# A change to a kernel

A Trainium2 kernel in Tile. Each change is traced through the code before it is run; then its result is given, and at the end why.

## The kernel

This version passes the check below. Parts that the changes do not touch are left out, as marked.

~~~python
from contextlib import ExitStack
import concourse.bass as bass
import concourse.tile as tile
from concourse import mybir
from concourse.bass import ds
from concourse.masks import make_identity
from concourse._compat import with_exitstack
F32 = mybir.dt.float32
BF16 = mybir.dt.bfloat16
I32 = mybir.dt.int32
U32 = mybir.dt.uint32
AF = mybir.ActivationFunctionType
ALU = mybir.AluOpType
AX = mybir.AxisListType
PSUM = bass.MemoryType.PSUM
DRAM = bass.MemoryType.DRAM
P = 128
LN_EPS = 1e-5
NORM_EPS = 1e-12
GRP = 4
COLS = 8
RUN = 32
SUB = 18
def n_chunks(items, bins):
    return (items + bins * (P - 1)) // P
@with_exitstack
def gps_kernel(ctx: ExitStack, tc: tile.TileContext, x, src, dst, ew, wqkvT, bqkv, wprojT, bproj,
               temp, gate_w, gate_b, wpack, b2, gamma, beta, out):
    nc = tc.nc
    N, C = x.shape
    H = temp.shape[1]
    D = C // H
    NE = gate_w.shape[1]
    ROW = wpack.shape[1]
    KC = C // P
    FF = next(f for f in range(P, 8192, P) if KC * f + (f // P) * C + f // P == ROW)
    NF = FF // P
    EP, EC = src.shape
    NT = (N + P - 1) // P
    CHM = n_chunks(2 * N, NE)
    SCALE = float(D) ** 0.25
    ND = D // 2 + 1
    NQ = ND * D
    FW = NQ + D + 1
    HH = P // D
    NF2 = H // HH
    FPC = P // D
    NJ = (ND - 1) // FPC
    MAIN = (ND - 1) * D
    TAIL = FW - MAIN
    KG0 = NF2 * TAIL
    KS0 = KG0 + NF2 * P
    HD = D // 2
    assert MAIN == 512 and NJ * FPC == ND - 1 and KS0 + NF2 <= 512
    NS = EC // COLS
    HC = COLS // 2
    LIST = SUB * P
    BROW = LIST + RUN
    NROW = 2 * NT * BROW + P * RUN
    assert EC == NS * COLS and NT <= 64 and EP < P and EP > 96 and N < 2 ** 13
    assert C == KC * P and HH * D == P and NF2 == KC and GRP * P == 512
    def rows_of(t):
        return min(P, N - t * P)
    groups = [list(range(g, min(g + GRP, NT))) for g in range(0, NT, GRP)]
    def rows_dma(eng, dram, sb, g, store):
        full = [t for t in g if rows_of(t) == P]
        if full:
            d = dram[full[0] * P:(full[-1] + 1) * P, :].rearrange("(t p) c -> p t c", p=P)
            s = sb[:, :len(full), :]
            eng.dma_start(d, s) if store else eng.dma_start(s, d)
        for t in g:
            r = rows_of(t)
            if r < P:
                d, s = dram[t * P:t * P + r, :], sb[:r, t - g[0], :]
                eng.dma_start(d, s) if store else eng.dma_start(s, d)
    const = ctx.enter_context(tc.tile_pool(name="const", bufs=1))
    dram = ctx.enter_context(tc.tile_pool(name="dram", bufs=1, space=DRAM))
    big = ctx.enter_context(tc.tile_pool(name="big", bufs=1))
    xn_d = dram.tile([N, C], F32, name="xn_d")
    xb_d = dram.tile([NT * P, C], F32, name="xb_d")
    es_d = [dram.tile([2 * NROW], F32, name=f"es{i}_d") for i in range(2)]
    ln_d = dram.tile([1 + NT * P, C], F32, name="ln_d")
    ys_d = dram.tile([1 + 2 * NT * P + P, C], F32, name="ys_d")
    WROW = ROW + C
    wp_d = dram.tile([NE * P, WROW], F32, name="wp_d")
    hold = big.tile([P, GRP * len(groups), C], F32, name="hold")
    acc = big.tile([P, NT, C], F32, name="acc")
    def early(o, dtype=F32):
        return acc.rearrange("p t c -> p (t c)")[:, o * EC:(o + 1) * EC].bitcast(dtype)
    srci, dstl, ewf, tmpi, lanf, dstf = (early(i, t) for i, t in enumerate((I32, I32, F32, I32, F32, F32)))
    nc.sync.dma_start(srci[:EP], src)
    nc.scalar.dma_start(dstl[:EP], dst)
    nc.scalar.dma_start(ewf[:EP], ew)
    ident = const.tile([P, P], F32, name="ident")
    make_identity(nc, ident)
    ones = const.tile([P, P], F32, name="ones")
    nc.vector.memset(ones, 1.0)
    before = const.tile([P, P], F32, name="before")
    nc.gpsimd.affine_select(out=before, in_=ones, pattern=[[1, P]], base=0, channel_multiplier=-1,
                            compare_op=ALU.is_gt, fill=0.0)
    iota = const.tile([P, P], F32, name="iota")
    nc.gpsimd.iota(iota, pattern=[[1, P]], base=0, channel_multiplier=0,
                   allow_small_or_imprecise_dtypes=True)
    pidx = const.tile([P, 1], F32, name="pidx")
    nc.gpsimd.iota(pidx, pattern=[[0, 1]], base=0, channel_multiplier=1,
                   allow_small_or_imprecise_dtypes=True)
    zeros = const.tile([P, 512], F32, name="zeros")
    nc.vector.memset(zeros, 0.0)
    wq = acc[:, NT - 2 * 3:, :].rearrange("p t c -> p (t c)").rearrange("p (k f) -> p k f", k=KC)
    bq = acc[:, NT - 3 * 3:NT - 2 * 3, :].rearrange("p t c -> p (t c)")
    nc.sync.dma_start(wq, wqkvT.rearrange("(k p) f -> p k f", p=P))
    wp = const.tile([P, KC, C], F32, name="wp")
    nc.sync.dma_start(wp, wprojT.rearrange("(k p) f -> p k f", p=P))
    gw = const.tile([P, KC, NE], F32, name="gw")
    nc.sync.dma_start(gw, gate_w.rearrange("(k p) f -> p k f", p=P))
    def row_bcast(v, n, name, t=None):
        if t is None:
            t = const.tile([P, n], F32, name=name)
        nc.sync.dma_start(t, bass.AP(tensor=v.tensor, offset=v.offset, ap=[[0, P], [1, n]]))
        return t
    row_bcast(bqkv, 3 * C, "bq", bq)
    bp = row_bcast(bproj, C, "bp")
    gb = row_bcast(gate_b, NE, "gb")
    gam = row_bcast(gamma, C, "gam")
    bet = row_bcast(beta, C, "bet")
    fac = const.tile([P, 2, H], F32, name="fac")
    nc.sync.dma_start(fac[:, 0], bass.AP(tensor=temp.tensor, offset=temp.offset, ap=[[0, P], [1, H]]))
    nc.vector.tensor_scalar(fac[:, 0], fac[:, 0], SCALE, None, op0=ALU.mult)
    nc.vector.memset(fac[:, 1], SCALE)
    eps = const.tile([P, 2, H], F32, name="eps")
    nc.vector.memset(eps[:, 0], NORM_EPS / SCALE)
    nc.vector.memset(eps[:, 1], NORM_EPS)
    NTE = NT + (-NT) % GRP
    ohall = const.tile([P, NTE, 2, NE], BF16, name="ohall")
    nc.gpsimd.memset(ohall, 0.0)
    rankm = const.tile([P, NT, 2], F32, name="rankm")
    nc.vector.memset(rankm, 0.0)
    top = const.tile([P, NT, 2], F32, name="top")
    nc.vector.memset(top, 0.0)
    WBUF = 4
    assert WBUF < CHM <= 512
    widx = const.tile([P, CHM], I32, name="widx")
    gidx = const.tile([P, CHM], I32, name="gidx")
    sidx = const.tile([P, CHM], I32, name="sidx")
    jidx = const.tile([P, CHM], F32, name="jidx")
    nc.gpsimd.iota(jidx, pattern=[[1, CHM]], base=0, channel_multiplier=0,
                   allow_small_or_imprecise_dtypes=True)
    entry = const.tile([P, 2 * NT], F32, name="entry")
    nc.gpsimd.iota(entry, pattern=[[1, 2 * NT]], base=1, channel_multiplier=2 * NT,
                   allow_small_or_imprecise_dtypes=True)
    spill = const.tile([P, 1], F32, name="spill")
    nc.gpsimd.iota(spill, pattern=[[0, 1]], base=1 + 2 * NT * P, channel_multiplier=1,
                   allow_small_or_imprecise_dtypes=True)
    beforeb = const.tile([P, P], BF16, name="beforeb")
    nc.vector.tensor_copy(beforeb, before)
    onesb = const.tile([P, P], BF16, name="onesb")
    nc.vector.memset(onesb, 1.0)
    ctr = const.tile([P, D + D], F32, name="ctr")
# ... lines 159 to 162 left out
    pair = const.tile([P, ND - 1, D], F32, name="pair")
    c0 = ctr[:, :]
    nc.vector.tensor_tensor(
        pair, bass.AP(tensor=c0.tensor, offset=c0.offset, ap=[c0.ap[0], [0, ND - 1], [1, D]]),
        bass.AP(tensor=c0.tensor, offset=c0.offset, ap=[c0.ap[0], [1, ND - 1], [1, D]]), op=ALU.add)
    nc.vector.tensor_copy(pair[:, 0, :], ctr[:, :D])
    pairf = pair.rearrange("p d i -> p (d i)")
    idv = ident.rearrange("p (h c) -> p h c", c=D)
    half = const.tile([P, HH, HD], F32, name="half")
    nc.vector.tensor_add(half, idv[:, :, :HD], idv[:, :, HD:])
    headof = const.tile([P, HH], F32, name="headof")
    nc.vector.tensor_reduce(headof, idv, AX.X, ALU.add)
    headof2 = const.tile([P, HH], F32, name="headof2")
    nc.vector.tensor_reduce(headof2, ident.rearrange("p (a h c) -> p h a c", h=HH, c=HD), AX.XY, ALU.add)
    blk1 = const.tile([P, HH, D], F32, name="blk1")
    nc.vector.tensor_copy(blk1, headof[:, :, None].to_broadcast([P, HH, D]))
    s4 = const.tile([P, 1], F32, name="s4")
    nc.vector.memset(s4, SCALE ** 4)
    qT = [hold[:, GRP * g:GRP * (g + 1), :].rearrange("p t c -> p (t c)")
          .rearrange("p (k n) -> p k n", k=KC) for g in range(len(groups))]
    wsq = const.tile([P, NF2, NJ, P], F32, name="wsq")
    wtl = const.tile([NF2 * HH * HD, NF2, P], F32, name="wtl")
    wlin = const.tile([P, NF2, P], F32, name="wlin")
    wden = const.tile([P, NF2, P], F32, name="wden")
    wcol = const.tile([P, 2, NF2], F32, name="wcol")
    def stats(mv, i, src_ap, r, pool):
        st = pool.tile([P, 6], F32, name="bst", bufs=3)
        nc.vector.bn_stats(st[:r], src_ap)
        nc.vector.bn_aggr(mv[:r, i, :], st[:r])
    def transposed(pool, ps_pool, src_ap, r, name, ps_name):
        ps = ps_pool.tile([P, KC, P], F32, name=ps_name)
        for k in range(KC):
            nc.tensor.transpose(ps[:, k, :r], src_ap[:, k * P:(k + 1) * P], ident[:r, :r])
        t = pool.tile([P, KC, P], F32, name=name, bufs=2)
        nc.scalar.copy(t[:, :, :r], ps[:, :, :r])
        return t
    def features(pool, ext, h0, r):
        f = pool.tile([P, HH, FW], F32, name="feat", tag="feat", bufs=2)
        e = ext[:r, h0:h0 + HH, :]
        nc.vector.tensor_tensor(
            bass.AP(tensor=f.tensor, offset=f.offset,
                    ap=[[f.ap[0][0], r], [FW, HH], [D, ND], [1, D]]),
            bass.AP(tensor=e.tensor, offset=e.offset,
                    ap=[e.ap[0], [e.ap[1][0], HH], [0, ND], [1, D]]),
            bass.AP(tensor=e.tensor, offset=e.offset,
                    ap=[e.ap[0], [e.ap[1][0], HH], [1, ND], [1, D]]),
            op=ALU.mult)
        nc.scalar.copy(f[:r, :, NQ:NQ + D], e[:, :, 0:D])
        nc.scalar.copy(f[:r, :, NQ + D:FW], ones[:r, :HH].rearrange("p (h o) -> p h o", o=1))
        return f
    nodes = ctx.enter_context(ExitStack())
    edge = nodes.enter_context(tc.tile_pool(name="edge", bufs=1))
    pgn = nodes.enter_context(tc.tile_pool(name="pgnn", bufs=1, space=PSUM))
    dsti = edge.tile([P, NT, SUB], I32, name="dsti")
    lane = edge.tile([P, NT, SUB], F32, name="lane")
    wedge = edge.tile([P, NT, SUB], F32, name="wedge")
    okf = edge.tile([P, 1], F32, name="okf")
    flag = edge.tile([1, 1], I32, name="flag")
    per = 2 * NROW // P
    assert NROW * 2 == per * P
    for e in es_d:
        v = e.rearrange("(p n) -> p n", p=P)
        for o in range(0, per, 2048):
            n = min(2048, per - o)
            z = bass.AP(tensor=zeros.tensor, offset=zeros.offset,
                        ap=[zeros.ap[0], [0, n // 512], [1, 512]]) if n % 512 == 0 else None
            if z is not None:
                nc.gpsimd.dma_start(v[:, o:o + n].rearrange("p (a b) -> p a b", b=512), z)
            else:
                for q in range(o, o + n, 512):
                    m = min(512, o + n - q)
                    nc.gpsimd.dma_start(v[:, q:q + m], zeros[:, :m])
    srt = ExitStack()
    sp = srt.enter_context(tc.tile_pool(name="sort", bufs=1))
    spp = srt.enter_context(tc.tile_pool(name="sort_p", bufs=1, space=PSUM))
    if rows_of(NT - 1) < P:
        nc.sync.dma_start(xb_d[N:NT * P, :], zeros[:NT * P - N, :C])
    nc.sync.dma_start(ln_d[0:1, :], zeros[:1, :C])
    if rows_of(NT - 1) < P:
        r0 = rows_of(NT - 1)
        nc.sync.dma_start(ln_d[1:, :].rearrange("(p t) c -> p t c", t=NT)[r0:, NT - 1, :],
                          zeros[:P - r0, :C])
    binf = sp.tile([P, EC], F32, name="binf")
    rec = sp.tile([P, EC, 2], F32, name="rec")
# ... lines 247 to 254 left out
    rank = sp.tile([P, EC], F32, name="rank")
    pick = sp.tile([P, NS + 1], BF16, name="pick")
    isrow = sp.tile([P, 1], F32, name="isrow")
    nc.vector.tensor_scalar(isrow, pidx, float(EP), None, op0=ALU.is_equal)
    nc.vector.tensor_copy(pick, isrow.to_broadcast([P, NS + 1]))
    live = sp.tile([P, 1], F32, name="live")
    base = sp.tile([P, 1], F32, name="base")
    upper = sp.tile([P, 1], F32, name="upper")
    spare = sp.tile([P, 1], F32, name="spare")
    nc.vector.tensor_scalar(upper, pidx, 64.0, None, op0=ALU.is_ge)
    nc.vector.scalar_tensor_tensor(spare, upper, -64.0, pidx, op0=ALU.mult, op1=ALU.add)
    nc.vector.tensor_scalar(live, spare, float(NT), None, op0=ALU.is_lt)
    nc.vector.scalar_tensor_tensor(base, upper, float(NT), spare, op0=ALU.mult, op1=ALU.add)
    nc.vector.tensor_scalar(base, base, float(BROW), None, op0=ALU.mult)
    nc.vector.tensor_scalar(spare, pidx, float(RUN), float(2 * NT * BROW), op0=ALU.mult, op1=ALU.add)
    nc.vector.tensor_sub(base, base, spare)
    nc.vector.tensor_mul(base, base, live)
    nc.vector.tensor_add(base, base, spare)
    nc.vector.tensor_scalar(base, base, 2.0, None, op0=ALU.mult)
    nc.vector.tensor_scalar(live, live, -2.0, None, op0=ALU.mult)
    nc.vector.scalar_tensor_tensor(base, live, -float(LIST), base, op0=ALU.mult, op1=ALU.add)
    room = sp.tile([P, 1], F32, name="room")
    nc.vector.memset(room, float(LIST))
    OHB = 5
    ohs, ohfs, crows = [], [], []
    for i in range(OHB):
        ohs.append(sp.tile([P, COLS * NT + 16], BF16, name=f"oh{i}"))
        ohfs.append(sp.tile([P, COLS * NT + 16], F32, name=f"ohf{i}"))
        crows.append(sp.tile([P, 2, 64], BF16, name=f"crow{i}"))
        nc.gpsimd.memset(ohfs[i], 0.0)
        nc.gpsimd.memset(crows[i], 0.0)
    cum = spp.tile([P, 512], F32, name="cum")
    nc.tensor.matmul(cum, ones, zeros, start=True, stop=False, skip_group_check=True)
    rks, crs, ros, runs, idxs = {}, {}, {}, {}, {}
    def hot(s):
        oh = ohs[s % OHB]
        nc.vector.tensor_tensor(
            oh[:EP, :COLS * NT].rearrange("p (c b) -> p c b", b=NT),
            iota[:EP, None, :NT].to_broadcast([EP, COLS, NT]),
            binf[:EP, s * COLS:(s + 1) * COLS, None].to_broadcast([EP, COLS, NT]), op=ALU.is_equal)
        rk = spp.tile([P, COLS, NT], F32, name="rk", bufs=2)
        ohc = oh[:EP, :COLS * NT].rearrange("p (c b) -> p c b", b=NT)
        nc.tensor.matmul(rk, beforeb[:EP, :], ohc, start=True, stop=False, skip_group_check=True)
        for h in range(2):
            c0 = h * HC
            for k in range(1, HC):
                nc.tensor.matmul(rk[:, c0 + k:c0 + HC, :], onesb[:EP, :], ohc[:, c0:c0 + HC - k, :],
                                 start=False, stop=k == HC - 1, skip_group_check=True)
        rks[s] = rk
    def cast(s):
        nc.scalar.copy(ohfs[s % OHB][:EP, :COLS * NT], ohs[s % OHB][:EP, :COLS * NT])
    def counts(s):
        crow = crows[s % OHB]
        nc.scalar.copy(crow[96:, :, :NT],
                       rks[s][96:].rearrange("p (h c) b -> p h c b", h=2)[:, :, HC - 1, :])
        for lo, h, o in ((0, 0, 1), (0, 1, 1), (64, 0, 0), (64, 1, 1)):
            nc.tensor.matmul(cum[lo:lo + 64, s + o:NS + 1], crow[96:, h, :], pick[96:, s + o:], start=False,
                             stop=False, skip_group_check=True)
    def place(s):
        rk, oh = rks.pop(s), ohs[s % OHB]
        prod = sp.tile([P, COLS, NT], F32, name="prod", bufs=2)
        nc.vector.tensor_tensor(prod[:EP], rk[:EP],
                                oh[:EP, :COLS * NT].rearrange("p (c b) -> p c b", b=NT), op=ALU.mult)
        rs = rank[:EP, s * COLS:(s + 1) * COLS]
        nc.vector.tensor_reduce(rs, prod[:EP], AX.X, ALU.add)
        ohr = sp.tile([P, COLS, RUN], F32, name="ohr", bufs=2)
        nc.vector.tensor_tensor(ohr[:EP], iota[:EP, None, :RUN].to_broadcast([EP, COLS, RUN]),
                                rs[:, :, None].to_broadcast([EP, COLS, RUN]), op=ALU.is_equal)
        cr = sp.tile([P, COLS, RUN, 2], F32, name="cr", bufs=3)
        nc.gpsimd.tensor_tensor(cr[:EP], ohr[:EP, :, :, None].to_broadcast([EP, COLS, RUN, 2]),
                                rec[:EP, s * COLS:(s + 1) * COLS, None, :]
                                .to_broadcast([EP, COLS, RUN, 2]), op=ALU.mult)
        crs[s] = cr
    def collect(s):
        cr, ohf = crs.pop(s), ohfs[s % OHB]
        ro = spp.tile([P, 2 * RUN], F32, name="ro", bufs=2)
        for c in range(HC):
            for h in range(2):
                k = h * HC + c
                nc.tensor.matmul(ro[64 * h:64 * h + 64], ohf[:EP, k * NT:k * NT + 64],
                                 cr[:EP, k].rearrange("p r f -> p (r f)"), start=c == 0, stop=c == HC - 1,
                                 skip_group_check=True)
        ros[s] = ro
    def evict(s):
        run = sp.tile([P, 2 * RUN], F32, name="run", bufs=4)
        nc.scalar.copy(run, ros.pop(s))
        idx = sp.tile([P, 1], I32, name="idx", bufs=4)
        left = sp.tile([P, 1], F32, name="left", bufs=4)
        nc.scalar.activation(left, cum[:, s:s + 1], AF.Relu, scale=-1.0, bias=room)
        nc.scalar.activation(idx, left, AF.Identity, scale=live, bias=base)
        runs[s], idxs[s] = run, idx
    def scatter(s):
        e = es_d[s % 2]
        nc.gpsimd.indirect_dma_start(
            out=e.rearrange("(n k) -> n k", k=2 * RUN),
            out_offset=bass.IndirectOffsetOnAxis(ap=idxs.pop(s), axis=1), in_=runs.pop(s), in_offset=None)
    lns = {}
    def norm_load(g):
        xg = sp.tile([P, GRP, C], F32, name="xl", bufs=3)
        rows_dma(nc.sync, x, xg, g, False)
        mv = sp.tile([P, GRP, 2], F32, name="mvl", bufs=3)
        if rows_of(g[-1]) < P:
            nc.vector.memset(mv, 1.0)
        lns[g[0]] = xg, mv
    def norm_stats(t):
        xg, mv = lns[t - t % GRP]
        stats(mv, t % GRP, xg[:rows_of(t), t % GRP, :], rows_of(t), sp)
    def norm_out(g):
# ... lines 363 to 365 left out
        std = sp.tile([P, GRP], F32, name="std", bufs=2)
# ... lines 367 to 371 left out
        nb = sp.tile([P, GRP], F32, name="nb", bufs=2)
        nc.vector.scalar_tensor_tensor(nb[:, :n], mv[:, :n, 0], -1.0, std[:, :n], op0=ALU.mult,
                                       op1=ALU.mult)
        xo = sp.tile([P, GRP, C], F32, name="xo", bufs=2)
# ... lines 376 to 382 left out
    def piece():
        while pieces:
            try:
                next(pieces[0])
                return
            except StopIteration:
                pieces.pop(0)
    with tc.manual_schedule():
# ... lines 391 to 416 left out
        bad = sp.tile([P, 2], F32, name="bad")
        nc.vector.memset(bad, 0.0)
        top1 = sp.tile([P, 1], F32, name="top1")
# ... lines 420 to 422 left out
        nbad = spp.tile([P, 2], F32, name="nbad")
# ... lines 424 to 428 left out
    gp = nodes.enter_context(tc.tile_pool(name="gnn", bufs=1))
    def unpack(b0, n):
        parts = []
        for e in es_d:
            for h in range(2):
                t = gp.tile([P, 7, SUB, 2], F32, name="part", bufs=4)
# ... lines 435 to 441 left out
        both = gp.tile([P, 7, SUB], I32, name="both", bufs=2)
# ... lines 443 to 447 left out
    CHE = NT * SUB
# ... lines 449 to 451 left out
    def fetch(j):
        b, o = divmod(j, SUB)
        m = gp.tile([P, C], F32, name="msg", bufs=10)
        nc.gpsimd.indirect_dma_start(
            out=m, out_offset=None, in_=xn_d,
            in_offset=bass.IndirectOffsetOnAxis(ap=dsti[:, b, o:o + 1], axis=0))
        s = gp.tile([P, P], F32, name="sel", bufs=10)
        nc.vector.tensor_scalar(s, iota, lane[:, b, o:o + 1], wedge[:, b, o:o + 1], op0=ALU.is_equal,
                                op1=ALU.mult)
        msgs[j] = m, s
    def seg(n, ahead=8):
        state["owed"] += n
        while state["owed"] > 0:
# ... lines 465 to 476 left out
            if o == 0:
                state["ps"] = pgn.tile([P, C], F32, name="agg")
# ... lines 479 to 485 left out
    work = sums.enter_context(tc.tile_pool(name="work1", bufs=2))
    pgs = ExitStack()
    pgm = pgs.enter_context(tc.tile_pool(name="pa", bufs=1, space=PSUM))
    gram = pgm.tile([P, NF2 + 1, 512], F32, name="gram")
# ... lines 490 to 493 left out
    def qkv_load(g):
        xa = work.tile([P, GRP, C], F32, name="xa", bufs=2)
        rows_dma(nc.sync, xn_d, xa, g, False)
        xas[g[0]] = xa
    def qkv(t):
# ... lines 499 to 502 left out
        o = pgm.tile([P, 2, 512], F32, name="qkv")
# ... lines 504 to 510 left out
    def gram_tile(t, n):
        r, gi, i = rows_of(t), t // GRP, t % GRP
        o = qkvs.pop(t)
        qk = work.tile([P, 2 * H, D], F32, name="qk")
        nc.vector.tensor_add(qk[:r].rearrange("p h d -> p (h d)"), o[:r, 0, :2 * C], bq[:r, :2 * C])
        sq = work.tile([P, 2 * H, D], F32, name="sq", bufs=1)
        nc.scalar.activation(sq[:r], qk[:r], AF.Square)
        vt = work.tile([P, C], F32, name="vt")
# ... lines 519 to 522 left out
        nrm = work.tile([P, 2 * H], F32, name="nrm")
# ... lines 524 to 529 left out
        ext = work.tile([P, H, D + D // 2], F32, name="ext")
        nc.vector.tensor_mul(ext[:r, :, :D], qk[:r, H:, :], nrm[:r, H:, None].to_broadcast([r, H, D]))
        nc.scalar.copy(ext[:r, :, D:], ext[:r, :, :D // 2])
        kn = work.tile([P, C], F32, name="kn")
        nc.scalar.copy(kn[:r].rearrange("p (h d) -> p h d", d=D), ext[:r, :, :D])
        qn = work.tile([P, H, D], F32, name="qn")
        nc.vector.tensor_mul(qn[:r], qk[:r, :H, :], nrm[:r, :H, None].to_broadcast([r, H, D]))
        last = t == NT - 1
        for hf in range(NF2):
            f = features(work, ext, hf * HH, r)
            if hf == 0:
                tp = pgm.tile([P, KC, P], F32, name="tp")
# ... lines 542 to 570 left out
    with tc.If(fv > 0):
        with tc.tile_pool(name="all", bufs=1) as ap_, tc.tile_pool(name="all_p", bufs=1, space=PSUM) as app:
            s0 = ap_.tile([P, EC], I32, name="s0")
            d0 = ap_.tile([P, EC], I32, name="d0")
            w0 = ap_.tile([P, EC], F32, name="w0")
            f0 = ap_.tile([P, EC], F32, name="f0")
# ... lines 577 to 580 left out
            fsum = ap_.tile([P, C], F32, name="fsum")
            fcol = ap_.tile([P, 2, COLS], F32, name="fcol")
            icol = ap_.tile([P, COLS], I32, name="icol")
            with tc.For_i(0, NT, 1) as fb:
                nc.sync.dma_start(fsum, xb_d[ds(fb * P, P), :])
                with tc.For_i(0, EC, COLS) as fc:
# ... lines 587 to 589 left out
                    fp_ = app.tile([P, C], F32, name="fp_")
                    for k in range(COLS):
                        fm = ap_.tile([P, C], F32, name="fm", bufs=2)
# ... lines 593 to 595 left out
                        fs = ap_.tile([P, P], F32, name="fs", bufs=2)
# ... lines 597 to 603 left out
    work = sums.enter_context(tc.tile_pool(name="workw", bufs=1))
    gsum = work.tile([P, NF2 + 1, 512], F32, name="gsum")
    nc.scalar.copy(gsum, gram)
    pgs.close()
    with tc.tile_pool(name="pw", bufs=2, space=PSUM) as pw:
        conv = work.tile([P, NJ, D], F32, name="conv", bufs=1)
        for j in range(NJ):
            ps = pw.tile([P, P], F32, name="wps")
# ... lines 612 to 614 left out
        convt = work.tile([D, D], F32, name="convt", bufs=1)
        nc.vector.tensor_add(convt, ctr[:D, :D], ctr[:D, HD:HD + D])
        nc.vector.tensor_scalar(convt, convt, -0.5, None, op0=ALU.mult)
        spread = work.tile([TAIL, 2 * P], F32, name="spread", bufs=1)
# ... lines 619 to 624 left out
        def masked(o, ps, by, f):
            n = o.shape[0]
            nc.vector.scalar_tensor_tensor(
                o.rearrange("p (h c) -> p h c", c=D), ps.rearrange("p (h c) -> p h c", c=D), f,
                by[:n, :, None].to_broadcast([n, HH, D]), op0=ALU.mult, op1=ALU.mult)
        for hf in range(NF2):
            gT = work.tile([P, NJ + 1, P], F32, name="gT", bufs=1)
            for j in range(NJ):
                ps = pw.tile([P, P], F32, name="wps")
                nc.tensor.transpose(ps, gsum[:, hf, j * P:(j + 1) * P], ident)
                nc.scalar.copy(gT[:, j, :], ps)
            ps = pw.tile([P, P], F32, name="wps")
# ... lines 637 to 639 left out
            ps = pw.tile([P, P], F32, name="wps")
# ... lines 641 to 644 left out
            ps = pw.tile([P, P], F32, name="wps")
            nc.tensor.matmul(ps, spread[:, :P], gT[:TAIL, NJ, :], start=True, stop=True)
            masked(wtl[:, hf, :], ps, headof2, 0.5 / N)
            ps = pw.tile([P, P], F32, name="wps")
# ... lines 649 to 658 left out
    work = mixs.enter_context(tc.tile_pool(name="work3", bufs=2))
    pb = mixs.enter_context(tc.tile_pool(name="pb", bufs=1, space=PSUM))
    xbs = {}
    def base_load(gi):
        if gi < len(groups):
            xg = work.tile([P, GRP, C], F32, name="xg", bufs=2)
            g = groups[gi]
            nc.sync.dma_start(xg[:, :len(g), :], xb_d[g[0] * P:(g[-1] + 1) * P, :]
                              .rearrange("(t p) c -> p t c", p=P))
            xbs[gi] = xg
    def square(ps, w):
        sq = work.tile([P, 512], F32, name="sqf", bufs=10)
        nc.scalar.activation(sq[:, :w], ps[:, :w], AF.Square)
        return sq
    def start_group(gi):
        g = groups[gi]
        w = sum(rows_of(t) for t in g)
        ps = pb.tile([P, 512], F32, name="fp", bufs=4)
        for hf in range(NF2):
            nc.tensor.matmul(ps[hf * HH * HD:(hf + 1) * HH * HD, :w], half.rearrange("p h c -> p (h c)"),
                             qT[gi][:, hf, :w], start=True, stop=True)
        return dict(gi=gi, g=g, w=w, q=qT[gi], tail=square(ps, w), qf={}, rec={}, y={},
                    oT=work.tile([P, KC, 512], F32, name="oT"))
    def sums_of(G, hf, j):
        w, out = G["w"], []
        for h in range(HH):
            ps = pb.tile([P, 512], F32, name="fp", bufs=4)
            nc.tensor.matmul(ps[:, :w], pairf[h * D:(h + 1) * D, j * P:(j + 1) * P],
                             G["q"][h * D:(h + 1) * D, hf, :w], start=True, stop=True)
            out.append(square(ps, w))
        return out
    def apply(G, hf, j, f):
        w = G["w"]
        if j == 0:
            y = G["y"][hf] = pb.tile([P, 512], F32, name="y")
            o = hf * HH * HD
            nc.tensor.matmul(y[:, :w], wlin[:, hf, :], G["q"][:, hf, :w], start=True, stop=False,
                             skip_group_check=True)
            nc.tensor.matmul(y[:, :w], wtl[o:o + HH * HD, hf, :], G["tail"][o:o + HH * HD, :w],
                             start=False, stop=False, skip_group_check=True)
        y = G["y"][hf]
        for h in range(HH):
            nc.tensor.matmul(y[h * D:(h + 1) * D, :w], wsq[:, hf, j, h * D:(h + 1) * D],
                             f[h][:, :w], start=False, stop=j == NJ - 1, skip_group_check=True)
        if j == NJ - 1:
            nc.vector.scalar_tensor_tensor(G["oT"][:, hf, :w], y[:, :w], wcol[:, 0, hf:hf + 1],
                                           G["rec"][hf][:, :w], op0=ALU.add, op1=ALU.mult)
    def forms(G, hf):
        w = G["w"]
        den = pb.tile([P, 512], F32, name="den")
        nc.tensor.matmul(den[:, :w], wden[:, hf, :], G["q"][:, hf, :w], start=True, stop=True)
        t = G["qf"][hf] = work.tile([P, 512], F32, name="qf")
        nc.vector.scalar_tensor_tensor(t[:, :w], den[:, :w], wcol[:, 1, hf:hf + 1],
                                       G["q"][:, hf, :w], op0=ALU.add, op1=ALU.mult)
    def inverse(G, hf):
        w = G["w"]
        den = pb.tile([P, 512], F32, name="den")
        nc.tensor.matmul(den[:, :w], blk1.rearrange("p h c -> p (h c)"), G["qf"][hf][:, :w], start=True,
                         stop=True)
        t = G["rec"][hf] = work.tile([P, 512], F32, name="rec")
        nc.scalar.activation(t[:, :w], den[:, :w], AF.Identity, bias=s4)
        for c in range(0, w, P):
            nc.vector.reciprocal(t[:, c:min(c + P, w)], t[:, c:min(c + P, w)])
    def project(G, i):
        t = G["g"][i]
        r, xg = rows_of(t), xbs[G["gi"]]
        pj = pb.tile([P, C], F32, name="pj", tag="den")
# ... lines 726 to 731 left out
        if i == 0:
            G["mv"] = work.tile([P, GRP, 2], F32, name="mv")
            if rows_of(G["g"][-1]) < P:
                nc.vector.memset(G["mv"], 1.0)
        nc.vector.tensor_add(hold[:r, t, :], hold[:r, t, :], acc[:r, t, :])
        stats(G["mv"], i, hold[:r, t, :], r, work)
    tots = [const.tile([P, NE], F32, name="tot0")]
    nc.vector.memset(tots[0], 0.0)
    def gate(G):
        g, n, mv = G["g"], len(G["g"]), G["mv"]
        rstd = work.tile([P, GRP], F32, name="rstd")
# ... lines 743 to 746 left out
        nb = work.tile([P, GRP], F32, name="nb")
        nc.vector.scalar_tensor_tensor(nb[:, :n], mv[:, :n, 0], -1.0, rstd[:, :n], op0=ALU.mult,
                                       op1=ALU.mult)
        i8 = work.tile([P, GRP, 8], U32, name="i8")
        def normed(i):
            r, t = rows_of(g[i]), g[i]
            nc.scalar.activation(acc[:r, t, :], hold[:r, t, :], AF.Identity, scale=rstd[:r, i:i + 1],
                                 bias=nb[:r, i:i + 1])
        yield
        normed(0)
        for i, t in enumerate(g):
            r = rows_of(t)
            yield
            tp = pb.tile([P, KC, P], F32, name="tp", tag="gt")
            for k in range(KC):
                nc.tensor.transpose(tp[:, k, :r], acc[:r, t, k * P:(k + 1) * P], ident[:r, :r])
            xT = work.tile([P, KC, P], F32, name="xT", bufs=1)
            nc.scalar.copy(xT[:, :, :r], tp[:, :, :r])
            if i + 1 < n:
                normed(i + 1)
            if i == n - 1:
                rows = ln_d[1:, :].rearrange("(p t) c -> p t c", t=NT)
                for p0, p1, a, b in [(0, P, 0, n)] if r == P else [(0, P, 0, n - 1), (0, r, n - 1, n)]:
                    if a < b:
                        nc.sync.dma_start(rows[p0:p1, g[a]:g[b - 1] + 1, :], acc[p0:p1, g[a]:g[b - 1] + 1, :])
            yield
            lg = pb.tile([P, NE], F32, name="lg", tag="gt")
            for k in range(KC):
                nc.tensor.matmul(lg[:r], xT[:, k, :r], gw[:, k, :], start=k == 0, stop=k == KC - 1)
            ls = work.tile([P, NE], F32, name="ls")
            nc.vector.tensor_add(ls[:r], lg[:r], gb[:r])
            m8 = work.tile([P, 8], F32, name="m8")
# ... lines 779 to 782 left out
        i2 = work.tile([P, GRP, 2], F32, name="i2")
        for a, b in [(0, n)] if rows_of(g[-1]) == P else [(0, n - 1), (n - 1, n)]:
            if a < b:
                r = rows_of(g[b - 1])
                nc.vector.tensor_copy(i2[:r, a:b, :], i8[:r, a:b, 0:2])
                nc.vector.tensor_tensor(
                    ohall[:r, g[a]:g[b - 1] + 1, :, :],
                    iota[:r, None, None, :NE].to_broadcast([r, b - a, 2, NE]),
                    i2[:r, a:b, :, None].to_broadcast([r, b - a, 2, NE]), op=ALU.is_equal)
        yield
        rk = pb.tile([P, 2 * GRP + 1, NE], F32, name="rk", tag="gt")
        oh = ohall.rearrange("p t k e -> p (t k) e")[:, 2 * g[0]:, :]
        m = 2 * n
        nc.tensor.matmul(rk[:, :m + 1, :], beforeb, oh[:, 0:m + 1, :], start=True, stop=False,
                         skip_group_check=True)
        for k in range(1, m + 1):
            nc.tensor.matmul(rk[:, k:m + 1, :], onesb, oh[:, 0:m + 1 - k, :], start=False, stop=k == m,
                             skip_group_check=True)
        rt = work.tile([P, 2 * GRP + 1, NE], F32, name="rt", bufs=1)
        yield
        tot = const.tile([P, NE], F32, name=f"tot{len(tots)}")
        nc.vector.tensor_tensor(rt[:, :m + 1, :], rk[:, :m + 1, :],
                                tots[-1][:, None, :].to_broadcast([P, m + 1, NE]), op=ALU.add)
        nc.vector.tensor_copy(tot, rt[:, m, :])
        tots.append(tot)
        nc.vector.tensor_tensor(rt[:, :m, :], rt[:, :m, :], oh[:, :m, :], op=ALU.mult)
        nc.vector.tensor_reduce(rankm[:, g[0]:g[-1] + 1, :].rearrange("p t k -> p (t k)"), rt[:, :m, :],
                                AX.X, ALU.add)
    gates = []
    def tick():
        while gates:
            try:
                next(gates[0])
                return True
            except StopIteration:
                gates.pop(0)
        return False
    with tc.manual_schedule():
        base_load(0)
        state["dve"] = True
        prev = last = None
        for gi in range(len(groups)):
            G = start_group(gi)
            for hf in range(NF2):
                for j in range(NJ):
# ... lines 828 to 837 left out
                    if prev and 0 <= i < len(prev["g"]):
                        project(prev, i)
                        if i == len(prev["g"]) - 1:
                            gates.append(gate(prev))
                            xbs.pop(prev["gi"])
                            base_load(gi + 1)
# ... lines 844 to 846 left out
            xg, n = xbs[gi], len(G["g"])
            nc.vector.tensor_add(xg[:, :n, :], xg[:, :n, :], bp[:, None, :].to_broadcast([P, n, C]))
            prev = G
        apply(*last)
        for i in range(len(prev["g"])):
            project(prev, i)
        gates.append(gate(prev))
        while tick():
            seg(2)
        assert state["a"] == CHE
    mixs.close()
    nodes.close()
    NTP = 2 * NT
    with tc.tile_pool(name="list", bufs=1) as lp, tc.tile_pool(name="list_p", bufs=1, space=PSUM) as lpp, \
            tc.manual_schedule():
        nci = lp.tile([P, NE], I32, name="nci")
        nc.vector.tensor_scalar(nci, tots[-1], float(P - 1), None, op0=ALU.add)
        nc.vector.tensor_scalar(nci, nci, 7, None, op0=ALU.logical_shift_right)
        nchunk = lp.tile([P, NE], F32, name="nchunk")
        nc.vector.tensor_copy(nchunk, nci)
        cend = lp.tile([P, NE], F32, name="cend")
        nc.vector.tensor_tensor_scan(cend, nchunk, zeros[:, :NE], 0.0, op0=ALU.add, op1=ALU.add)
        base = lp.tile([P, NE], F32, name="base")
        nc.vector.tensor_sub(base, cend, nchunk)
        nc.vector.tensor_scalar(base, base, float(P), 1.0, op0=ALU.mult, op1=ALU.add)
        ob = lp.tile([P, NTP, NE], F32, name="ob")
        nc.vector.tensor_tensor(ob, ohall[:, :NT].rearrange("p t k e -> p (t k) e"),
                                base[:, None, :].to_broadcast([P, NTP, NE]), op=ALU.mult)
        slot = lp.tile([P, NTP], F32, name="slot")
        nc.vector.tensor_reduce(slot, ob, AX.X, ALU.add)
        sloti = lp.tile([P, NTP], I32, name="sloti")
        nc.vector.scalar_tensor_tensor(sloti, slot, -1.0, rankm.rearrange("p t k -> p (t k)"),
                                       op0=ALU.add, op1=ALU.add)
        hl = lp.tile([P, 2, NTP], I32, name="hl")
        nc.vector.tensor_scalar(hl[:, 0], sloti, 7, None, op0=ALU.logical_shift_right)
        nc.vector.tensor_scalar(hl[:, 1], sloti, P - 1, None, op0=ALU.bitwise_and)
        hlf = lp.tile([P, 2, NTP], F32, name="hlf")
        nc.vector.tensor_copy(hlf, hl)
        pl = lpp.tile([P, CHM], F32, name="pl")
        BAT = 14
        for c0 in range(0, NTP, BAT):
            w = min(BAT, NTP - c0)
            hi1 = lp.tile([P, BAT, CHM], F32, name="hi1", bufs=2)
            nc.vector.tensor_tensor(hi1[:, :w], jidx[:, None, :].to_broadcast([P, w, CHM]),
                                    hlf[:, 0, c0:c0 + w, None].to_broadcast([P, w, CHM]), op=ALU.is_equal)
            lo1 = lp.tile([P, BAT, P], F32, name="lo1", bufs=2)
            nc.vector.tensor_tensor(lo1[:, :w], iota[:, None, :].to_broadcast([P, w, P]),
                                    hlf[:, 1, c0:c0 + w, None].to_broadcast([P, w, P]), op=ALU.is_equal)
            dve = c0 // BAT % 2 == 1
            if dve:
                nc.vector.tensor_tensor(hi1[:, :w], hi1[:, :w], entry[:, c0:c0 + w, None]
                                        .to_broadcast([P, w, CHM]), op=ALU.mult)
            for c in range(w):
                if not dve:
                    nc.scalar.mul(hi1[:, c, :], hi1[:, c, :], entry[:, c0 + c:c0 + c + 1])
                nc.tensor.matmul(pl, lo1[:, c, :], hi1[:, c, :], start=c0 + c == 0, stop=c0 + c == NTP - 1)
            if c0 == 0:
                ge = lp.tile([P, CHM, NE], F32, name="ge")
                nc.vector.tensor_tensor(ge, jidx[:, :, None].to_broadcast([P, CHM, NE]),
                                        cend[:, None, :].to_broadcast([P, CHM, NE]), op=ALU.is_ge)
                ef = lp.tile([P, CHM], F32, name="ef")
                nc.vector.tensor_reduce(ef, ge, AX.X, ALU.add)
                nc.vector.tensor_scalar(ef, ef, float(NE - 1), float(P), op0=ALU.min, op1=ALU.mult)
                nc.vector.tensor_scalar(widx, ef, pidx, None, op0=ALU.add)
                same = lp.tile([P, CHM], F32, name="same")
                nc.vector.tensor_tensor(same[:, WBUF:], ef[:, WBUF:], ef[:, :CHM - WBUF], op=ALU.is_equal)
                nc.vector.scalar_tensor_tensor(same[:, WBUF:], same[:, WBUF:], float(NE * P), ef[:, WBUF:],
                                               op0=ALU.mult, op1=ALU.add)
                nc.vector.tensor_scalar(widx[:, WBUF:], same[:, WBUF:], pidx, None, op0=ALU.add)
        nc.vector.tensor_scalar(gidx, pl, 1.0, None, op0=ALU.add)
        nc.vector.tensor_scalar(gidx, gidx, 1, None, op0=ALU.logical_shift_right)
        none = lp.tile([P, CHM], F32, name="none")
        nc.vector.tensor_scalar(none, pl, 0.0, spill, op0=ALU.is_equal, op1=ALU.mult)
        nc.vector.tensor_tensor(sidx, none, pl, op=ALU.add)
    with tc.tile_pool(name="moe", bufs=3) as mp, tc.tile_pool(name="pm", bufs=2, space=PSUM) as pm, \
            tc.manual_schedule():
        W2 = KC * FF
        B1 = W2 + NF * C
        wts = [mp.tile([P, WROW], F32, name=f"wt{b}", bufs=1) for b in range(WBUF)]
        xcs, xTs, hTs, ycs = {}, {}, {}, {}
        def weights(j):
            nc.gpsimd.indirect_dma_start(
                out=wts[j % WBUF], out_offset=None, in_=wp_d,
                in_offset=bass.IndirectOffsetOnAxis(ap=widx[:, j:j + 1], axis=0),
                bounds_check=NE * P - 1, oob_is_err=False)
        def tokens(j):
            xcs[j] = mp.tile([P, C], F32, name="xc", bufs=8)
            nc.gpsimd.indirect_dma_start(
                out=xcs[j], out_offset=None, in_=ln_d,
                in_offset=bass.IndirectOffsetOnAxis(ap=gidx[:, j:j + 1], axis=0))
        def turn(j, k):
            if k == 0:
                xTs[j] = pm.tile([P, KC, P], F32, name="tp"), mp.tile([P, KC, P], F32, name="xcT")
            ps, t = xTs[j]
            nc.tensor.transpose(ps[:, k, :], xcs[j][:, k * P:(k + 1) * P], ident)
            if k == KC - 1:
                nc.scalar.copy(t, ps)
        def hidden(j, f):
            wt, xT = wts[j % WBUF], xTs[j][1]
            if f == 0:
                hTs[j] = mp.tile([P, NF, P], F32, name="hT", bufs=2)
            ph = pm.tile([P, P], F32, name="ph", bufs=4)
            for k in range(KC):
                nc.tensor.matmul(ph, wt[:, k * FF + f * P:k * FF + (f + 1) * P], xT[:, k, :], start=k == 0,
                                 stop=k == KC - 1)
            nc.scalar.activation(hTs[j][:, f, :], ph, AF.Relu, bias=wt[:, B1 + f:B1 + f + 1])
        def result(j, f):
            wt, hT = wts[j % WBUF], hTs[j]
            if f == 0:
                ycs[j] = pm.tile([P, C], F32, name="py"), mp.tile([P, C], F32, name="yc", bufs=4)
                nc.vector.tensor_add(xcs[j], xcs[j], wt[:, ROW:])
            py, yc = ycs[j]
            nc.tensor.matmul(py, hT[:, f, :], wt[:, W2 + f * C:W2 + (f + 1) * C], start=f == 0,
                             stop=f == NF - 1)
            if f == NF - 1:
                nc.vector.tensor_add(yc, py, xcs.pop(j))
                xTs.pop(j), hTs.pop(j)
        def back(j):
            nc.gpsimd.indirect_dma_start(
                out=ys_d, out_offset=bass.IndirectOffsetOnAxis(ap=sidx[:, j:j + 1], axis=0),
                in_=ycs.pop(j)[1], in_offset=None)
        for j in range(4):
            tokens(j)
            if j < WBUF - 1:
                weights(j)
        for k in range(KC):
            turn(0, k)
        nc.vector.tensor_sub(top[:, :, 1], top[:, :, 1], top[:, :, 0])
        nc.scalar.activation(top[:, :, 1], top[:, :, 1], AF.Exp)
        nc.vector.tensor_scalar(top[:, :, 0], top[:, :, 1], 1.0, None, op0=ALU.add)
        nc.vector.reciprocal(top[:, :, 0], top[:, :, 0])
        nc.vector.tensor_mul(top[:, :, 1], top[:, :, 1], top[:, :, 0])
        for j in range(CHM + 1):
            for f in range(NF):
                if j < CHM:
                    hidden(j, f)
                if j + 1 < CHM and f < KC:
                    turn(j + 1, f)
                lag, part = divmod(f + NF // 2, NF)
                if 0 <= j - 1 + lag < CHM:
                    result(j - 1 + lag, part)
                if f == 0 and j + 4 < CHM:
                    tokens(j + 4)
                if f == NF // 2 - 1:
                    if j + WBUF - 1 < CHM:
                        weights(j + WBUF - 1)
                    if j:
                        back(j - 1)
# ... lines 995 to 997 left out
    with tc.tile_pool(name="fin", bufs=2) as fp, tc.manual_schedule():
        ys = ys_d[1:1 + 2 * NT * P, :].rearrange("(p t k) c -> p t k c", t=NT, k=2)
        loads, outs = {}, {}
        def load(gi):
            g = groups[gi]
            y = loads[gi] = fp.tile([P, GRP, 2, C], F32, name="y2", bufs=4)
            for i, t in enumerate(g):
                if rows_of(t) < P:
                    nc.sync.dma_start(y[:rows_of(t), i], ys[:rows_of(t), t])
            full = [t for t in g if rows_of(t) == P]
            if full:
                nc.sync.dma_start(y[:, :len(full)], ys[:, full[0]:full[-1] + 1])
        def scaled(gi):
            y = loads[gi]
            for i, t in enumerate(groups[gi]):
                r = rows_of(t)
                nc.scalar.mul(y[:r, i, 0, :], y[:r, i, 0, :], top[:r, t, 0:1])
        def combine(gi):
            g, y = groups[gi], loads.pop(gi)
            n = len(g)
            z = fp.tile([P, GRP, C], F32, name="z", bufs=6)
            mv = fp.tile([P, GRP, 2], F32, name="mv", bufs=3)
# ... lines 1020 to 1028 left out
            rstd = fp.tile([P, GRP], F32, name="rstd", bufs=3)
# ... lines 1030 to 1032 left out
        def normed(gi):
            g, (z, mv, rstd) = groups[gi], outs[gi]
            n = len(g)
            nc.vector.reciprocal(rstd[:, :n], rstd[:, :n])
            nb = fp.tile([P, GRP], F32, name="nb", bufs=3)
            nc.vector.scalar_tensor_tensor(nb[:, :n], mv[:, :n, 0], -1.0, rstd[:, :n], op0=ALU.mult,
                                           op1=ALU.mult)
            for i, t in enumerate(g):
                r = rows_of(t)
                nc.scalar.activation(z[:r, i, :], z[:r, i, :], AF.Identity, scale=rstd[:r, i:i + 1],
                                     bias=nb[:r, i:i + 1])
                nc.gpsimd.tensor_tensor(z[:r, i, :], z[:r, i, :], gam[:r], op=ALU.mult)
        def finish(gi):
            g, z = groups[gi], outs.pop(gi)[0]
            n, r = len(g), rows_of(g[-1])
            for a, b, r in [(0, n, P)] if r == P else [(0, n - 1, P), (n - 1, n, r)]:
                if a < b:
                    nc.vector.tensor_add(z[:r, a:b, :], z[:r, a:b, :], hold[:r, g[a]:g[b - 1] + 1, :])
            rows_dma(nc.sync, out, z, g, True)
# ... lines 1052 to 1065 left out
def _edge_shape(n):
    p = next(p for p in range(P, 0, -1) if n % p == 0)
    return p, n // p
def kernel(x, src, dst, edge_weight, L0_mix_Wqkv, L0_mix_bqkv, L0_mix_Wproj, L0_mix_bproj,
# ... lines 1070 to 1081 left out
    wpack = np.concatenate([
        a["w1"].reshape(e, c // P, P, f).transpose(0, 2, 1, 3).reshape(e * P, -1),
        a["w2"].reshape(e, f // P, P, c).transpose(0, 2, 1, 3).reshape(e * P, -1),
        a["b1"].reshape(e, f // P, P).transpose(0, 2, 1).reshape(e * P, -1)], axis=1)
    ins = [
        ("x", a["x"]), ("src", a["src"].reshape(es)), ("dst", a["dst"].reshape(es)),
# ... lines 1088 to 1090 left out
        ("gamma", a["gamma"][None]), ("beta", a["beta"][None])]
    nc = bacc.Bacc("TRN2", target_bir_lowering=False, num_devices=1)
    arrays, args = {}, []
    for name, v in ins:
        v = np.ascontiguousarray(v)
        arrays[f"in_{name}"] = v
        args.append(nc.dram_tensor(f"in_{name}", v.shape, mybir.dt.from_np(v.dtype),
                                   kind="ExternalInput").ap())
    args.append(nc.dram_tensor("out_0", a["x"].shape, F32, kind="ExternalOutput").ap())
    with tile.TileContext(nc) as tc:
# ... lines 1101 to 1104 left out
~~~

## The check

Each version is built for the chip and then run in the instruction-level simulator with its race detector on. The run must end, and the outputs must be finite and agree with the reference within bounds. A version can fail by a data race, a semaphore race, a deadlock, NaN or inf, wrong values, a read of memory that it has not written, or a refusal by the build. The simulator fills memory that was never written with NaN and refuses most reads of bytes that still belong to an earlier tile. Tile gives a tile its slot at its first write; tiles of one tag take their slots in the order in which the code first writes them, while other ready work may be reordered; a deadlock over slots is found when the kernel is built.

## Change 1, to the kernel above

~~~diff
--- before.py
+++ after.py
@@ -137,13 +137,17 @@
     nc.vector.memset(rankm, 0.0)
     top = const.tile([P, NT, 2], F32, name="top")
     nc.vector.memset(top, 0.0)
-    WBUF = 4
+    WBUF = 6
+    CHL = (CHM + WBUF - 1) // WBUF
     assert WBUF < CHM <= 512
     widx = const.tile([P, CHM], I32, name="widx")
     gidx = const.tile([P, CHM], I32, name="gidx")
     sidx = const.tile([P, CHM], I32, name="sidx")
-    jidx = const.tile([P, CHM], F32, name="jidx")
-    nc.gpsimd.iota(jidx, pattern=[[1, CHM]], base=0, channel_multiplier=0,
+    jidx = const.tile([P, CHL * WBUF], F32, name="jidx")
+    nc.gpsimd.iota(jidx, pattern=[[1, CHL * WBUF]], base=0, channel_multiplier=0,
+                   allow_small_or_imprecise_dtypes=True)
+    jlane = const.tile([P, CHL, WBUF], F32, name="jlane")
+    nc.gpsimd.iota(jlane, pattern=[[1, CHL], [0, WBUF]], base=0, channel_multiplier=0,
                    allow_small_or_imprecise_dtypes=True)
     entry = const.tile([P, 2 * NT], F32, name="entry")
     nc.gpsimd.iota(entry, pattern=[[1, 2 * NT]], base=1, channel_multiplier=2 * NT,
@@ -882,12 +886,24 @@
         nc.vector.tensor_scalar(hl[:, 1], sloti, P - 1, None, op0=ALU.bitwise_and)
         hlf = lp.tile([P, 2, NTP], F32, name="hlf")
         nc.vector.tensor_copy(hlf, hl)
+        held = lp.tile([P, CHL * WBUF], F32, name="held")
+        nc.vector.tensor_scalar(held, jidx, cend[:, NE - 1:NE], None, op0=ALU.is_lt)
+        lanes = lp.tile([P, 3, WBUF], F32, name="lanes")
+        nc.vector.tensor_reduce(lanes[:, 0], held.rearrange("p (i l) -> p l i", l=WBUF), AX.X, ALU.add)
+        nc.vector.tensor_tensor_scan(lanes[:, 1], lanes[:, 0], zeros[:, :WBUF], 0.0, op0=ALU.add, op1=ALU.add)
+        nc.vector.tensor_sub(lanes[:, 2], lanes[:, 1], lanes[:, 0])
+        cidx = lp.tile([P, CHL, WBUF], F32, name="cidx")
+        nc.vector.tensor_tensor(cidx, jlane, lanes[:, 2][:, None, :].to_broadcast([P, CHL, WBUF]), op=ALU.add)
+        cidx = cidx.rearrange("p i l -> p (i l)")
+        full = lp.tile([P, CHL * WBUF], F32, name="full")
+        nc.vector.scalar_tensor_tensor(full, cidx, 1.0, held, op0=ALU.add, op1=ALU.mult)
+        nc.vector.tensor_scalar(full, full, -1.0, None, op0=ALU.add)
         pl = lpp.tile([P, CHM], F32, name="pl")
         BAT = 14
         for c0 in range(0, NTP, BAT):
             w = min(BAT, NTP - c0)
             hi1 = lp.tile([P, BAT, CHM], F32, name="hi1", bufs=2)
-            nc.vector.tensor_tensor(hi1[:, :w], jidx[:, None, :].to_broadcast([P, w, CHM]),
+            nc.vector.tensor_tensor(hi1[:, :w], full[:, None, :CHM].to_broadcast([P, w, CHM]),
                                     hlf[:, 0, c0:c0 + w, None].to_broadcast([P, w, CHM]), op=ALU.is_equal)
             lo1 = lp.tile([P, BAT, P], F32, name="lo1", bufs=2)
             nc.vector.tensor_tensor(lo1[:, :w], iota[:, None, :].to_broadcast([P, w, P]),
@@ -902,7 +918,7 @@
                 nc.tensor.matmul(pl, lo1[:, c, :], hi1[:, c, :], start=c0 + c == 0, stop=c0 + c == NTP - 1)
             if c0 == 0:
                 ge = lp.tile([P, CHM, NE], F32, name="ge")
-                nc.vector.tensor_tensor(ge, jidx[:, :, None].to_broadcast([P, CHM, NE]),
+                nc.vector.tensor_tensor(ge, cidx[:, :CHM, None].to_broadcast([P, CHM, NE]),
                                         cend[:, None, :].to_broadcast([P, CHM, NE]), op=ALU.is_ge)
                 ef = lp.tile([P, CHM], F32, name="ef")
                 nc.vector.tensor_reduce(ef, ge, AX.X, ALU.add)
~~~

### Trace

**Step 1. The hunks.**
- Hunk 1, `WBUF = 6`: alters every expression with `WBUF`: the `assert`, the `same` slices, the list `wts` (tags `wt0` to `wt5`, `bufs=1`), the index `j % WBUF`, the guard `j < WBUF - 1` and the lead `j + WBUF - 1`.
- Hunk 1, `CHL`, `jidx`, `jlane`: `jidx` grows to `CHL * WBUF` columns; `jlane` is a new const tile `[P, CHL, WBUF]`.
- Hunk 2: new SBUF tiles `held`, `lanes`, `cidx`, `full` in pool `list`; `hi1` now compares `full[:, :CHM]` instead of `jidx`.
- Hunk 3: `ge` compares `cidx[:, :CHM]` instead of `jidx`.
- No PSUM tile and no hand-written semaphore is touched.

**Step 2. Are the new const tiles written and wide enough?** CHL is the ceiling of CHM / 6, so `CHL * WBUF` is at least CHM. With CHM = 20 taken as a sample, CHL = 4 and there are 24 columns. The iota writes all 24 of `jidx`. For `jlane`, the pattern `[[1, CHL], [0, WBUF]]` puts i at (i, l), so flat column j holds j // 6. Both come from GpSimd into SBUF. The slices `[:, :CHM]` stay inside. Closed by the two iota calls.

**Step 3. Is the lane arithmetic a bijection?** `held` is 1 where j < `cend[:, NE - 1]`, the total T; its scalar is a `[P, 1]` F32 column already written by the scan. Take T = 15, so columns 0 to 14 are held. Lane counts, from the reduce over `"p (i l) -> p l i"`, are 3, 3, 3, 2, 2, 2. The scan gives 3, 6, 9, 11, 13, 15; the subtraction gives offsets 0, 3, 6, 9, 11, 13.

Position 0 gets chunk 0, position 1 gets 3, position 6 gets 1, position 14 (lane 2, i = 2) gets 8, position 11 (lane 5, i = 1) gets 14. Positions 0 to 14 cover chunks 0 to 14 once each. `full` is (cidx + 1) * held - 1, so it is cidx where held and -1 elsewhere. The scan's second operand `zeros[:, :WBUF]` is 6 wide, as is `lanes[:, 0]`. All new operands are F32 in SBUF on VectorE, at partition 0. Correct.

**Step 4. Can -1 in `full` match something?** Absent tokens in a partial last tile keep zero in `ohall` and `rankm`, so `slot` is 0 and `sloti` is -1. The high part is `logical_shift_right` by 7 on I32. The Trainium skill, on DVE raw-bit mode, says logical shifts are exact on the 32-bit lane; a logical shift of all ones by 7 gives 33554431, not -1. The F32 copy is about 3.4e7. No match with -1, nor with any chunk number. Unheld columns therefore get `pl` = 0, `gidx` = 0 and a `spill` row, as empty chunks did. Closed by that shift.

**Step 5. Does `ef` stay legal for unheld positions?** In the sample, position 15 is lane 3, i = 2, cidx = 11, which is lane 4's first chunk; it names a valid expert. Position 17 has cidx 15 = T, so `ge` counts all NE, and the `min` with `NE - 1` holds it. The index lies below NE * P. Its outputs go to spill rows. Harmless.

**Step 6. Is the skip of repeated weights still sound?** `same[:, WBUF:]` compares `ef[j]` with `ef[j - 6]`, and `wts[j % WBUF]` is the buffer used six positions earlier. On equality `widx` gains NE * P and exceeds `bounds_check=NE * P - 1`, with `oob_is_err=False`, so the buffer keeps what it has. This presumes that position j - 6 filled that buffer. Positions 0 to 5 always carry an in-range `widx`, so each must actually be fetched once. That leads to the loader's loops.

**Step 7. Which `weights(j)` are issued?** The prologue is `for j in range(4):` with `tokens(j)` and `if j < WBUF - 1: weights(j)`. Before, the guard was j < 3 and issued 0, 1, 2; the main loop then added `weights(j + WBUF - 1)`, starting at 3. Now the guard is j < 5, but the range ends at 3. Issued: 0, 1, 2, 3.

The main loop at j = 0 issues `weights(5)`, at j = 1 `weights(6)`, and so on. The call `weights(4)` comes from neither place. Buffers 0 to 3 and 5 are filled by their first positions; `wts[4]` is next named by `weights(10)`, issued at j = 5 if CHM exceeds 10.

**Step 8. Does anything read `wts[4]` before then?** `assert WBUF < CHM` makes CHM at least 7, so the loop reaches j = 4. There `hidden(4, 0)` takes `wt = wts[4 % 6]` and runs `nc.tensor.matmul(ph, wt[:, k * FF + ...], xT[:, k, :], ...)`, then uses `wt[:, B1 + f:...]` as the bias. In code order this precedes j = 5, so even a later `weights(10)` is no writer for it. `result(4, ...)` also reads `wt[:, ROW:]`. The left-out lines 995 to 997 stand after the loop body's last shown line and cannot precede this read. Every data size meets this. It is a read of a tile with no earlier write, a finding certain on every schedule.

**Step 9. Reuse of buffers otherwise.** At loop trip j and f = NF // 2 - 1, `weights(j + 5)` goes into slot (j - 1) % 6. `result(j - 1, NF - 1)` is issued just before it in that same f trip, since f + NF // 2 = NF - 1 with lag 0. For j = 7, `weights(12)` enters slot 0 after position 6's last use. Tile draws the write-after-read edge. The token lead stays at 4 and `xc` keeps `bufs=8`, unchanged.

**Step 10. Space.** The two extra `wt` tiles cost 2 * WROW * 4 bytes per partition. FF, NT and EC are not numbers in the printed code, so no total can be formed. A refusal for space stays possible but unshown.

**Step 11. Weighing.** The lane renumbering holds. The fault is the missing `weights(4)`: the range of 4 caps a guard that now asks for 5. `hidden(4, 0)` then reads `wts[4]`, which nothing has written. This would be met as a read of unwritten memory; NaN downstream would come after it, and a build objection to the unwritten tile or for space is less likely. Forecast: failure by that read.

Verdict before the run: it reads memory that it has not written, or goes out of bounds (chance of passing: 3 in 100).

### Result

The version read memory that it had not written, or went out of bounds.

~~~text
RuntimeError: Attempt to read data for sbuf tensor wt4_18662 (id: 3958) accessed memory that's potentially conflicting with
  - lo1_18593 (line 908, id: 3950)
~~~

## Trying a fix

Steps 7 and 8 found it: `weights(4)` is never issued. `wt4_18662` (id 3958) is the unfilled `wts[4]`; `lo1_18593` (line 908, id 3950) is the earlier tile still owning its bytes. The prologue must issue `WBUF - 1` weight loads but only four token loads.

~~~diff
--- before.py
+++ after.py
@@ -982,6 +982,7 @@
                 out=ys_d, out_offset=bass.IndirectOffsetOnAxis(ap=sidx[:, j:j + 1], axis=0),
                 in_=ycs.pop(j)[1], in_offset=None)
-        for j in range(4):
-            tokens(j)
+        for j in range(max(4, WBUF - 1)):
+            if j < 4:
+                tokens(j)
             if j < WBUF - 1:
                 weights(j)
~~~

The prologue now issues weights 0 to 4 and tokens 0 to 3; the main loop starts at `weights(5)` and `tokens(4)`, so each is issued once. `CHM` is at least 7, so column 4 exists. The failing version already got past the build, and no tile is added, so space should hold. The remaining risk is wrong values from the lane renumbering or the skip of repeated weights, which the first fault could hide. Chance of passing: 93 in 100.

The patched version passed the check.

The run confirms that the missing `weights(4)` was the only fault the check met; the lane renumbering and the skip of repeated weights passed with it at the tested size. The patched version was not run on a chip. The patch cures the fault: it supplies the missing load and gives up no overlap and no part of the change.

## Why change 1 failed

The check states the rule that decides the case: a tile must be written before it is read. With `WBUF = 4` the guard `if j < WBUF - 1:` issued 0, 1 and 2, and the main loop began at 3, so the range of 4 never cut the prologue short.

A chip would be harmed by the code's own logic: where position 4 holds tokens, leftover bytes serve as expert weights. Not run.

The trace in hindsight. Steps 7 and 8 decided it and hold in what they conclude. The lane sums of step 3 recount to 15, and the shift in step 4 gives 33554431. Step 8's claim that the left-out lines 995 to 997 "cannot precede this read" does not follow: if they stand inside the loop body, they run on trips 0 to 3 before `hidden(4, 0)`. It is the message, and not the printed code, that rules out a write of `wts[4]` there. Step 9 rests on a guess: "since f + NF // 2 = NF - 1" at f = NF // 2 - 1 holds for even NF only, and NF is not printed as a number. The first result settles step 10's doubt, since the simulator ran the failing version: there was space. The first failure did not test the lane renumbering; the patched version ran it to the end and passed.

To carry over. When a change deepens a ring of prefetched buffers, list the indices that the prologue and the main loop actually issue, checking that the prologue's loop range, and not just its guard, leaves no gap before the first index of the main loop.
